# A change to a kernel

A Trainium2 kernel in raw Bass. Each change is traced through the code before it is run; then its result is given, and at the end why.

## The inputs

From the reference program:

~~~python
kernel_name = 'mk_adaln_ffn_d1_seqx_r4_19da4c'
_drawn_inputs = setup_inputs
def setup_inputs(seed: int=0):
    np.random.seed(seed)
    _w = jnp.asarray
    def _rec_inputs():
        import jax
        import jax.numpy as jnp
        _rk = jax.random.key(seed)
        x = -7.109e-05 + 0.9999 * jax.random.normal(jax.random.fold_in(_rk, 1), (32, 64, 512), jnp.float32)
        _lenS = 64 - jax.random.randint(jax.random.fold_in(_rk, 7), (32,), 0, max(1, 64 // 4) + 1, jnp.int32)
        _lenS2 = 64 - jax.random.randint(jax.random.fold_in(_rk, 8), (32,), 0, max(1, 64 // 4) + 1, jnp.int32)
        itok_B_1_198 = jax.random.randint(jax.random.fold_in(_rk, 11), (32,), 1, 199, jnp.int32)
        return (x, itok_B_1_198)
    x, itok_B_1_198 = _rec_inputs()
    def _L0_cond_setup():
        import jax, jax.numpy as jnp
        import numpy as np
        B, C, T = (128, 64, 512)
        S, D = (200, 64)
        key = jax.random.key(seed)
        k1, k2, k3 = jax.random.split(key, 3)
        x = jax.random.normal(k1, (B, C, T), dtype=jnp.float32)
        conditions = jax.random.randint(k2, (B,), 0, S, dtype=jnp.int64)
        weights = jax.random.normal(k3, (S, C, D), dtype=jnp.float32) / jnp.sqrt(jnp.float32(C))
        return {'x': x, 'conditions': conditions, 'weights': weights}
    _L0_cond_all = _L0_cond_setup()
    _L0_cond_in = {k: v for k, v in _L0_cond_all.items() if k in ('weights',)}
    del _L0_cond_all
    def _L0_ffn_setup():
        import jax, jax.numpy as jnp
        import numpy as np
        HID = 512
        N_EXP = 32
        F_EXP = 192
        TOP_K = 6
        F_SH = 384
        B, S = (1, 256)
        key = jax.random.key(seed)
        ks = jax.random.split(key, 8)
        s = 0.02
        return {'hidden_states': jax.random.normal(ks[0], (B, S, HID), dtype=jnp.float32), 'gate_w': jax.random.normal(ks[1], (HID, N_EXP), dtype=jnp.float32) * s, 'wg': jax.random.normal(ks[2], (N_EXP, HID, F_EXP), dtype=jnp.float32) * s, 'wu': jax.random.normal(ks[3], (N_EXP, HID, F_EXP), dtype=jnp.float32) * s, 'wd': jax.random.normal(ks[4], (N_EXP, F_EXP, HID), dtype=jnp.float32) * s, 'sg': jax.random.normal(ks[5], (HID, F_SH), dtype=jnp.float32) * s, 'su': jax.random.normal(ks[6], (HID, F_SH), dtype=jnp.float32) * s, 'sd': jax.random.normal(ks[7], (F_SH, HID), dtype=jnp.float32) * s}
    _L0_ffn_all = _L0_ffn_setup()
    _L0_ffn_in = {k: v for k, v in _L0_ffn_all.items() if k in ('gate_w', 'wg', 'wu', 'wd', 'sg', 'su', 'sd')}
    del _L0_ffn_all
    return {'x': x, 'itok_B_1_198': itok_B_1_198, 'L0_cond_weights': _L0_cond_in['weights'], 'L0_ffn_gate_w': _L0_ffn_in['gate_w'], 'L0_ffn_wg': _L0_ffn_in['wg'], 'L0_ffn_wu': _L0_ffn_in['wu'], 'L0_ffn_wd': _L0_ffn_in['wd'], 'L0_ffn_sg': _L0_ffn_in['sg'], 'L0_ffn_su': _L0_ffn_in['su'], 'L0_ffn_sd': _L0_ffn_in['sd']}
def setup_inputs(seed=0):
    import zlib
    import numpy as np
    out = dict(_drawn_inputs(seed))
    spreads = {}
    factors = {'L0_ffn_gate_w': 5.004, 'L0_ffn_wg': 4.595, 'L0_ffn_wu': 4.495, 'L0_ffn_wd': 4.503}
    for name, (base, spread) in spreads.items():
        noise = np.random.default_rng([zlib.crc32(name.encode()), seed]).standard_normal(out[name].shape)
        drawn = base * np.exp(spread * noise) if base else spread * noise
        out[name] = jnp.asarray(drawn.astype(out[name].dtype))
    for name, factor in factors.items():
        out[name] = (out[name] * factor).astype(out[name].dtype)
    return out
~~~

## The kernel

This version passes the check below. Parts that the changes do not touch are left out, as marked.

~~~python
import concourse.bass as bass
from concourse import mybir
from contextlib import ExitStack
def adaln_moe_kernel(
    nc: bass.Bass,
    x: bass.AP,
    conditions: bass.AP,
    cond_weights: bass.AP,
    gate_w: bass.AP,
    wg: bass.AP,
    wu: bass.AP,
    wd: bass.AP,
    sg: bass.AP,
    su: bass.AP,
    sd: bass.AP,
    out: bass.AP,
):
    fp32 = mybir.dt.float32
    fp32r = mybir.dt.float32r
    bf16 = mybir.dt.bfloat16
    i32 = mybir.dt.int32
    u32 = mybir.dt.uint32
    ALU = mybir.AluOpType
    ACT = mybir.ActivationFunctionType
    AX = mybir.AxisListType.X
    ds = bass.ds
    P = 128
    B, C, H = x.shape
    S = cond_weights.shape[0]
    E, _, F = wg.shape
    FS = sg.shape[1]
    T = B * C
    NT = T // P
    HC = H // P
    FC = 2
    FP = F // FC
    SC = FS // P
    TOPK = 6
    TILES = T * TOPK // P + E
    ROW = H + E
    GT = 4
    NG = NT // GT
    STEPS = NG * SC
    RING = 4
    SPLIT_AHEAD = 2
    WGU, WD = HC * 2 * F, FC * H
    UNROLL = 4
    ROUNDS = TILES // UNROLL
    LAG = 2
    HOTS = 4
    SETS = TOPK * NT // HOTS
    HOT_STEP = 4
    HOT_SETS = SETS // (STEPS - HOT_STEP)
    POOL_HOTS = 3
    EQUAL_ABOVE = 16.635532
    rows_d = nc.dram_tensor("rows", [T + P, ROW], fp32).ap()
    sums_d = [nc.dram_tensor(f"sum{n}", [T + P, H], fp32).ap() for n in range(2)]
# ... lines 58 to 61 left out
    with ctx:
        def sb(name, shape, dt=fp32):
            return ctx.enter_context(nc.sbuf_tensor(name, shape, dt))
        def sem(name):
            return ctx.enter_context(nc.semaphore(name))
        SGU, SD, HID = HC * 2 * FS, SC * H, SC * GT * P
        arena = sb("arena", [P, 2 * (HC * T + SGU + SD + HID)], fp32r)
        def region(at, n):
            return arena[:, at:at + n]
        at = 0
# ... lines 72 to 80 left out
        ring = region(0, RING * 2 * (WGU + WD)).rearrange("p (r s n) -> p r s n", r=RING, s=2)
        at = RING * 2 * (WGU + WD)
        rowT = [region(at + n * 2 * H, 2 * H).rearrange("p (b c t) -> p b c t", b=2, c=HC) for n in range(2)]
        at += 4 * H
        assert sgu_at < at <= sd_at
        at = sd_at
        actT = [arena[0:FP, at + n * 2 * FC * P:at + (n + 1) * 2 * FC * P]
                .rearrange("p (b c t) -> p b c t", b=2, c=FC) for n in range(2)]
        raw = sb("raw", [P, 2 * (WGU + WD)])
        raw_sgu = raw[:, 0:SGU].rearrange("p (c f) -> p c f", c=HC)
        raw_sd = raw[:, SGU:SGU + SD].rearrange("p (c h) -> p c h", c=SC)
        raw_ring = raw.rearrange("p (r n) -> p r n", r=2)
# ... lines 93 to 100 left out
        hid_f = sb("hid_f", [P, 2, GT * P])
# ... lines 102 to 121 left out
        before = sb("before", [P, P], bf16)
        ones = sb("ones", [P, P], bf16)
        ident = sb("ident", [P, P])
# ... lines 125 to 145 left out
        to_idx = [sb(f"to_idx{s}", [P, 1], i32) for s in range(UNROLL)]
        hot = sb("hot", [P, E])
        weight = sb("weight", [P, 2])
        act_sb = sb("act_sb", [P, 2, F])
        bank = [ctx.enter_context(nc.psum_tensor(f"bank{i}", [P, 512], fp32)) for i in range(8)]
        Y_PS, YT_PS, LOGIT_PS = (bank[0], bank[1]), (bank[2], bank[3]), (bank[4], bank[5])
        RANK_PS, SMALL_PS, EXPERT_PS, SLOT_PS = bank[5], bank[6], bank[6], bank[5]
        SG_PS, SU_PS, SD_PS = (bank[0], bank[1]), (bank[2], bank[3]), (bank[4], bank[7])
        XT_PS, GU_PS, AT_PS, D_PS = ((bank[2 * n], bank[2 * n + 1]) for n in range(4))
        cond_in = sem("cond_in")
        x_in = [sem(f"x_in{n}") for n in range(2)]
        mix_in = [sem(f"mix_in{n}") for n in range(NG)]
        gate_in = sem("gate_in")
        shared_in = sem("shared_in")
        expert_in = [sem(f"expert_in{n}") for n in range(2)]
        experts_loaded = sem("experts_loaded")
# ... lines 162 to 211 left out
        gu_hi_set = sem("gu_hi_set")
        gu_lo_set = sem("gu_lo_set")
        d_hi_set = sem("d_hi_set")
        d_lo_set = sem("d_lo_set")
# ... lines 216 to 221 left out
        silu_set = sem("silu_set")
        act_set = sem("act_set")
        actT_done = sem("actT_done")
        actT_hi_set = sem("actT_hi_set")
        actT_lo_set = sem("actT_lo_set")
        down_done = sem("down_done")
# ... lines 228 to 233 left out
        def over_tiles(engine, step):
            for s in range(UNROLL):
                step(0, s, False)
            last_round = load_last_round(engine)
            with engine.Fori(1, ROUNDS - 1) as q:
                with engine.If(q < last_round):
                    for s in range(UNROLL):
                        step(q, s, False)
            for s in range(UNROLL):
                step(last_round, s, True)
            return last_round
        def load_last_round(engine):
            engine.wait_ge(tables_set, 1)
            return engine.snap(engine.value_load(rounds_between_i[0:1, 0:1], min_val=0, max_val=ROUNDS - 2) + 1)
        def tile(q, s):
            q, s = q + s // UNROLL, s % UNROLL
            return q * UNROLL + s, q, s
        def first(j, n):
            return isinstance(j, int) and j < n
        def adds_before(q, s):
            return q * 2 + s // 2
        def load_mix(engine, first_tile, tiles):
            engine.wait_ge(cond_in, 16)
            _, which = nc.values_load_multi_w_load_instructions(
                cond_sb[0:1, 2 * first_tile:2 * (first_tile + tiles)], engines=[engine.engine],
                min_val=0, max_val=S - 1)
            for k, c in enumerate(which):
                i, h = first_tile + k // 2, k % 2
                engine.dma_start(mix[h * C:(h + 1) * C, i, h * C:(h + 1) * C],
                                 cond_weights[ds(c, 1)].rearrange("s c d -> (s c) d")).then_inc(mix_in[i // GT], 16)
        SHARED_PIECES = [(n, min(512, SGU + SD - n)) for n in range(0, SGU + SD, 512)]
        SHARED_FROM = NT - len(SHARED_PIECES)
        def shared_piece(n, size):
            assert n + size <= SGU or n >= SGU
            if n < SGU:
                split = [region(sgu_at + part * SGU + n, size) for part in range(2)]
            else:
                split = [region(sd_at + part * SD + n - SGU, size) for part in range(2)]
            return raw[:, n:n + size], split[0], split[1]
        def gate_up_parts(e):
            return expert_parts(e, P, 0, WGU)
        def down_parts(e):
            return expert_parts(e, FP, WGU, WD)
        def expert_parts(e, p, n, size):
            return (raw_ring[0:p, ds(e % 2, 1), n:n + size].rearrange("p r n -> p (r n)"),
                    ring[0:p, ds(e % RING, 1), 0, n:n + size].rearrange("p r n -> p (r n)"),
                    ring[0:p, ds(e % RING, 1), 1, n:n + size].rearrange("p r n -> p (r n)"))
        @block.sync
        def _(sp):
            def load_x(g):
                sp.dma_start(x_sb[:, g % 2, :, :], x_v[:, GT * g:GT * g + GT, :]).then_inc(x_in[g % 2], 16)
            sp.dma_start(cond_sb[:, :], conditions.rearrange("(o b) -> o b", o=1)).then_inc(cond_in, 16)
            load_x(0)
            sp.dma_start(gate[:, :, :], gate_w.rearrange("(c p) e -> p c e", p=P)).then_inc(gate_in, 16)
            load_mix(sp, GT // 2, GT // 2)
            sp.wait_ge(mix_in[0], 16 * 2 * GT)
            load_x(1)
            for i in range(NT):
                sp.wait_ge(y_copied, i + 1)
# ... lines 293 to 308 left out
                .then_inc(inits_stored, 16)
            def load_expert(e, s):
                gu = raw_ring[:, s, 0:WGU].rearrange("p (c f) -> p c f", c=HC)
                down = raw_ring[0:FP, s, WGU:WGU + WD].rearrange("p (c h) -> p c h", c=FC)
                sp.dma_start(gu[:, :, 0:F], wg[ds(e, 1)].rearrange("e (c p) f -> p (e c) f", p=P))\
                    .then_inc(expert_in[s], 16)
                sp.dma_start(gu[:, :, F:2 * F], wu[ds(e, 1)].rearrange("e (c p) f -> p (e c) f", p=P))\
                    .then_inc(expert_in[s], 16)
                sp.dma_start(down, wd[ds(e, 1)].rearrange("e (c p) h -> p (e c) h", p=FP))\
                    .then_inc(expert_in[s], 16)
            sp.wait_ge(shared_lo_set, len(SHARED_PIECES))
            for e in range(2):
                load_expert(e, e)
            for e in range(2):
                sp.wait_ge(expert_in[e], 3 * 16)
                sp.sem_inc(experts_loaded, 1)
            for g in range(NG):
                for i in range(GT * g, GT * g + GT):
                    sp.wait_ge(s_sum_set, i + 1)
                    sp.dma_start(sums_d[0][i * P:(i + 1) * P, :], s_sum[:, i % 2, :]).then_inc(s_stored[i % 2], 16)
                if g < NG - 2:
                    load_x(g + 2)
                if g == 2:
                    sp.wait_ge(combine_set, 1)
                    sp.dma_start(rows_d[0:T, H:ROW].rearrange("(i p) e -> p i e", p=P), combine)\
                        .then_inc(combine_stored, 16)
            with sp.Fori(1, E // 2) as q:
                for s in range(2):
                    sp.wait_ge(gu_lo_set, q * 2 + s - 1)
                    sp.wait_ge(d_lo_set, q * 2 + s - 1)
                    load_expert(q * 2 + s, s)
                    sp.wait_ge(expert_in[s], (q + 1) * (3 * 16))
                    sp.sem_inc(experts_loaded, 1)
            last_round = load_last_round(sp)
            for n in range(2):
                sp.wait_ge(added[n], (last_round + 1) * (16 * UNROLL // 2))
            sp.wait_ge(d_lo_set, E)
            def load_sums(g):
                if g >= 2:
                    sp.wait_ge(out_stored[g % 2], 16 * (g // 2))
                second = raw_ring[:, g % 2, 0:GT * H].rearrange("p (i h) -> p i h", h=H)
                sp.dma_start(x_sb[:, g % 2, :, :], sums_v[0][:, GT * g:GT * g + GT, :]).then_inc(sums_in[g % 2], 16)
                sp.dma_start(second, sums_v[1][:, GT * g:GT * g + GT, :]).then_inc(sums_in[g % 2], 16)
# ... lines 352 to 358 left out
            for n in range(2):
                sp.wait_ge(out_stored[n], 16 * NG // 2)
        @block.gpsimd
        def _(pool):
            nc.gpsimd.memset(mix[0:C, :, C:P], 0.0).then_inc(mix_zero, 1)
            nc.gpsimd.memset(ident[:, :], 0.0).then_inc(pool_c, 1)
            nc.gpsimd.memset(ones[:, :], 1.0).then_inc(pool_c, 1)
            pool.wait_ge(pool_c, 2)
# ... lines 367 to 379 left out
            for n, size in SHARED_PIECES:
                whole, hi, lo = shared_piece(n, size)
                pool.wait_ge(shared_hi_set, n // 512 + 1)
                nc.gpsimd.tensor_tensor(lo, whole, hi.bitcast(fp32), ALU.subtract).then_inc(shared_lo_set, 1)
            pool.wait_ge(slot_part_set, 1)
            for n in range(SETS):
# ... lines 386 to 398 left out
            def gather(q, s):
                j, q, s = tile(q, s)
                if not first(j, UNROLL):
                    pool.wait_ge(rowT_done, j - UNROLL + 1)
                    pool.wait_ge(weight_set, j - UNROLL + 1)
                    pool.sem_inc(slots_freed, 1)
                nc.gpsimd.tensor_copy(from_idx[s][:, :], slot_token[:, ds(j, 1)]).then_inc(from_idx_set, 1)
                pool.wait_ge(from_idx_set, j + 1)
                pool.sem_inc(gathers_begun, 1)
                pool.indirect_dma_start(
                    out=row[:, s, :], out_offset=None, in_=rows_d,
                    in_offset=bass.IndirectOffsetOnAxis(ap=from_idx[s][:, 0:1], axis=0)).then_inc(row_in[s], 16)
            def scatter(q, s):
                j, q, s = tile(q, s)
                if not first(j, 2):
                    pool.wait_ge(added[s % 2], adds_before(q, s) * 16)
                    pool.sem_inc(adds_ended, 1)
                nc.gpsimd.tensor_copy(to_idx[s][:, :], slot_token[:, ds(j, 1)]).then_inc(to_idx_set, 1)
                pool.wait_ge(to_idx_set, j + 1)
                pool.wait_ge(result_set, j + 1)
                pool.sem_inc(adds_begun, 1)
                pool.indirect_dma_start(
                    out=sums_d[s % 2], out_offset=bass.IndirectOffsetOnAxis(ap=to_idx[s][:, 0:1], axis=0),
                    in_=result[s], in_offset=None, compute_op=ALU.add).then_inc(added[s % 2], 16)
            def step(q, s, last):
                j = q * UNROLL + s
                if not last:
                    gather(q, s + UNROLL)
                if not first(j, LAG):
                    scatter(q, s - LAG)
# ... lines 429 to 436 left out
        def _(act):
            load_mix(act, 0, GT // 2)
            def yT_high(i):
                act.wait_ge(yT_whole_set, i + 1)
                nc.scalar.copy(yT[0][:, :, i * P:(i + 1) * P], yT_whole[:, i % 2, :, :])\
                    .then_inc(yT_hi_set, 1)
            for i in range(NT):
                act.wait_ge(y_done, i + 1)
                if i >= 4:
                    act.wait_ge(y_stored[i % 4], 16 * (i // 4))
                    act.wait_ge(yT_done, i - 3)
                nc.scalar.copy(y_sb[:, i % 4, :], Y_PS[i % 2][:, :]).then_inc(y_copied, 1)
                if i >= 1:
                    yT_high(i - 1)
                if i >= SHARED_FROM:
                    act.wait_ge(shared_in, 48)
                    whole, hi, _ = shared_piece(*SHARED_PIECES[i - SHARED_FROM])
                    nc.scalar.copy(hi, whole).then_inc(shared_hi_set, 1)
            yT_high(NT - 1)
            act.wait_ge(ranked, NT)
            nc.scalar.activation(score, logit, ACT.Sigmoid).then_inc(scored, 1)
            for n in range(STEPS):
                g, f = n // SC, n % SC
                act.wait_ge(sg_done, n + 1)
                if n >= 2:
                    act.wait_ge(hid_lo_set, n - 1)
                nc.scalar.activation(hid_f[:, n % 2, :], SG_PS[n % 2][:, :], ACT.Silu).then_inc(s_silu_set, 1)
                act.wait_ge(hid_set, n + 1)
                if g >= 1:
                    act.wait_ge(sd_done, GT * g)
                nc.scalar.copy(hid[0][:, f, :], hid_f[:, n % 2, :]).then_inc(hid_hi_set, 1)
            def gate_up_high(e):
                whole, hi, _ = gate_up_parts(e)
                nc.scalar.copy(hi, whole).then_inc(gu_hi_set, 1)
            def down_high(e):
                whole, hi, _ = down_parts(e)
                nc.scalar.copy(hi, whole).then_inc(d_hi_set, 1)
            def rowT_high(q, s):
                j, q, s = tile(q, s)
                act.wait_ge(rowT_done, j + 1)
                if not first(j, 2):
                    act.wait_ge(gu_done, j - 1)
                nc.scalar.copy(rowT[0][:, s % 2, :, :], XT_PS[s % 2].rearrange("p (c t) -> p c t", c=HC))\
                    .then_inc(rowT_hi_set, 1)
            def store_result(q, s):
                j, q, s = tile(q, s)
                act.wait_ge(down_done, j + 1)
                if not first(j, UNROLL):
                    act.wait_ge(added[s % 2], (adds_before(q, s) - 1) * 16)
                nc.scalar.copy(result[s], D_PS[s % 2][:, :]).then_inc(result_set, 1)
            def actT_high(q, s):
                j, q, s = tile(q, s)
                act.wait_ge(actT_done, j + 1)
                if not first(j, 2):
                    act.wait_ge(down_done, j - 1)
                nc.scalar.copy(actT[0][:, s % 2, :, :],
                               AT_PS[s % 2][0:FP, 0:FC * P].rearrange("p (c t) -> p c t", c=FC))\
                    .then_inc(actT_hi_set, 1)
            def step(q, s, last):
                j = q * UNROLL + s
                act.wait_ge(gu_done, j + 1)
                if not first(j, 2):
                    act.wait_ge(actT_done, j - 1)
                nc.scalar.activation(act_sb[:, s % 2, :], GU_PS[s % 2][:, 0:F], ACT.Silu).then_inc(silu_set, 1)
                if not first(j, 1):
                    actT_high(q, s - 1)
                if not (last and s + 2 >= UNROLL):
                    rowT_high(q, s + 2)
                e = act.value_load(to_split_i[0:1, ds(j, 1)], min_val=0, max_val=E - 1)
                with act.If(e > 0):
                    act.wait_ge(experts_loaded, e + 1)
                    act.wait_ge(gu_done, j + 1)
                    act.sem_inc(splits_begun, 1)
                    gate_up_high(e)
                if not first(j, 2):
                    store_result(q, s - 2)
                with act.If(e > 0):
                    if not first(j, 2):
                        act.wait_ge(down_done, j - 1)
                        act.sem_inc(splits_begun, 1)
                    down_high(e)
            act.wait_ge(su_done, STEPS)
            for e in range(SPLIT_AHEAD):
                act.wait_ge(experts_loaded, e + 1)
                gate_up_high(e)
                down_high(e)
# ... lines 523 to 531 left out
        def _(dve):
            nc.vector.memset(mix[C:P, :, 0:C], 0.0).then_inc(mix_zero, 1)
            chain = [0]
            def link(ins):
                chain[0] += 1
                ins.then_inc(dve_c, 1)
                dve.wait_ge(dve_c, chain[0])
            def subtract(lo, whole, hi):
                return nc.vector.tensor_tensor(lo, whole, hi.bitcast(fp32), ALU.subtract)
            def transposed(i):
                dve.wait_ge(yT_done, i + 1)
                if i >= 2:
                    dve.wait_ge(logits_done, i - 1)
                nc.vector.tensor_copy(yT_whole[:, i % 2, :, :], YT_PS[i % 2].rearrange("p (c t) -> p c t", c=HC))\
                    .then_inc(yT_whole_set, 1)
            def yT_low(i):
                dve.wait_ge(yT_hi_set, i + 1)
                subtract(yT[1][:, :, i * P:(i + 1) * P], yT_whole[:, i % 2, :, :], yT[0][:, :, i * P:(i + 1) * P])\
                    .then_inc(yT_lo_set, 1)
            def rank_experts(i):
                dve.wait_ge(logits_done, i + 1)
                nc.vector.tensor_scalar(logit[:, i, :], LOGIT_PS[i % 2][:, 0:E], EQUAL_ABOVE, None, ALU.min)\
                    .then_inc(logits_copied, 1)
                dve.wait_ge(logits_copied, i + 1)
                link(nc.vector.max(best[:, i, :], logit[:, i, :]))
                nc.vector.max_index(best_i[:, i, :], best[:, i, :], logit[:, i, :]).then_inc(ranked, 1)
# ... lines 558 to 581 left out
            def count_tiles():
                dve.wait_ge(count_done, 1)
                link(nc.vector.tensor_copy(count[:, :], SMALL_PS[0:E, 0:1]))
                link(nc.vector.tensor_scalar(steps_lt[:, :], steps[:, :], count[:, 0:1], None, ALU.is_lt))
                link(nc.vector.tensor_reduce(count[:, :], steps_lt[:, :], AX, ALU.add))
                link(nc.vector.tensor_scalar(tiles_f[:, :], count[:, :], 1.0, None, ALU.add))
                nc.vector.tensor_copy(tiles_b[:, :], tiles_f[:, 0:1].to_broadcast([E, P])).then_inc(tiles_set, 1)
            def first_tiles():
                dve.wait_ge(first_done, 1)
                link(nc.vector.tensor_copy(first_col[:, :], SMALL_PS[0:E, 1:2]))
                nc.vector.tensor_copy(total[:, :], SMALL_PS[0:1, 2:3])
                link(nc.vector.tensor_copy(first_row[:, :], SMALL_PS[:, 32:32 + E]))
                nc.vector.tensor_scalar(reached[:, :], iota_j[0:E, :], first_col[:, 0:1], None, ALU.is_ge)\
                    .then_inc(first_copied, 1)
                dve.wait_ge(rank_done, 1)
                link(nc.vector.scalar_tensor_tensor(
                    slot, first_row[:, :].rearrange("p (o e) -> p o e", o=1).to_broadcast([P, NT, E]), float(P),
                    RANK_PS.rearrange("p (i e) -> p i e", e=E), ALU.mult, ALU.add))
            def slots_of_choices(choices):
                for k in choices:
                    link(nc.vector.tensor_tensor(picked[:, :, :], chosen[:, k, :, :], slot, ALU.mult))
                    link(nc.vector.tensor_reduce(slot_k[:, k, :], picked[:, :, :], AX, ALU.add))
            def slot_parts():
                link(nc.vector.tensor_copy(slot_i[:, :, :], slot_k[:, :, :]))
                nc.vector.tensor_scalar(slot_part_i[:, 0, :, :], slot_i[:, :, :], P - 1, None, ALU.bitwise_and)
                link(nc.vector.tensor_scalar(slot_part_i[:, 1, :, :], slot_i[:, :, :], P.bit_length() - 1, None,
                                             ALU.logical_shift_right))
                nc.vector.tensor_copy(slot_part[:, :, :, :], slot_part_i[:, :, :, :]).then_inc(slot_part_set, 1)
# ... lines 610 to 625 left out
            def weights():
                dve.wait_ge(scored, 1)
                dve.wait_ge(mask_set, 1)
                link(nc.vector.tensor_tensor(score, mask[:, :, :], score, ALU.mult))
                link(nc.vector.tensor_reduce(wsum[:, :], score, AX, ALU.add))
                link(nc.vector.tensor_scalar(wsum[:, :], wsum[:, :], 1e-20, None, ALU.add))
                link(nc.vector.reciprocal(wrec[:, :], wsum[:, :]))
                nc.vector.tensor_tensor(combine, score, wrec[:, :].rearrange("p (i o) -> p i o", o=1)
                                        .to_broadcast([P, NT, E]), ALU.mult).then_inc(combine_set, 1)
# ... lines 635 to 651 left out
            def add_x(i):
                g = i // GT
                if i % GT == 0:
                    dve.wait_ge(x_in[g % 2], 16 * (NG // 2 + g // 2 + 1))
                dve.wait_ge(sd_done, i + 1)
                if i >= 2:
                    dve.wait_ge(s_stored[i % 2], 16 * (i // 2))
                nc.vector.tensor_tensor(s_sum[:, i % 2, :], SD_PS[i % 2][:, :], x_sb[:, g % 2, i % GT, :],
                                        ALU.add).then_inc(s_sum_set, 1)
            for n in range(4):
                dve.wait_ge(y_stored[n], 16 * NT // 4)
            for n in range(STEPS):
# ... lines 664 to 666 left out
                nc.vector.tensor_tensor(hid_f[:, n % 2, :], hid_f[:, n % 2, :], SU_PS[n % 2][:, :],
                                        ALU.mult).then_inc(hid_set, 1)
                hot_sets = range((n + 1 - HOT_STEP) * HOT_SETS, (n + 2 - HOT_STEP) * HOT_SETS)
                if n + 1 < HOT_STEP or n + 1 == STEPS:
# ... lines 671 to 680 left out
                dve.wait_ge(hid_hi_set, n + 1)
                subtract(hid[1][:, f, :], hid_f[:, n % 2, :], hid[0][:, f, :]).then_inc(hid_lo_set, 1)
                for routing in between.get(n, []):
                    routing()
# ... lines 685 to 690 left out
                                           ALU.add, ALU.add).then_inc(slots_set, 1)
            def gate_up_low(e):
                dve.wait_ge(gu_hi_set, e + 1)
                whole, hi, lo = gate_up_parts(e)
                subtract(lo, whole, hi).then_inc(gu_lo_set, 1)
            def down_low(e):
                dve.wait_ge(d_hi_set, e + 1)
                whole, hi, lo = down_parts(e)
                subtract(lo, whole, hi).then_inc(d_lo_set, 1)
            def weigh(q, s):
                j, q, s = tile(q, s)
                dve.wait_ge(row_in[s], (q + 1) * 16)
                if not first(j, 2):
                    dve.wait_ge(act_set, j - 1)
                if not first(j, 1):
                    dve.wait_ge(weight_set, j)
                nc.vector.scalar_tensor_tensor(
                    hot[:, :], iota_e[:, :], tile_expert[:, ds(j + 1, 1)], row[:, s, H:ROW],
                    ALU.is_equal, ALU.mult, accum_out=weight[:, s % 2:s % 2 + 1]).then_inc(weight_set, 1)
            def rowT_low(q, s):
                j, q, s = tile(q, s)
                dve.wait_ge(rowT_hi_set, j + 1)
                subtract(rowT[1][:, s % 2, :, :], XT_PS[s % 2].rearrange("p (c t) -> p c t", c=HC),
                         rowT[0][:, s % 2, :, :]).then_inc(rowT_lo_set, 1)
            split_at = {}
            def to_split_at(j):
                return dve.value_load(to_split_i[0:1, ds(j, 1)], min_val=0, max_val=E - 1)
            def actT_low(q, s):
                j, q, s = tile(q, s)
                dve.wait_ge(actT_hi_set, j + 1)
                subtract(actT[1][:, s % 2, :, :], AT_PS[s % 2][0:FP, 0:FC * P].rearrange("p (c t) -> p c t", c=FC),
                         actT[0][:, s % 2, :, :]).then_inc(actT_lo_set, 1)
            def step(q, s, last):
                j = q * UNROLL + s
                dve.wait_ge(silu_set, j + 1)
                dve.wait_ge(weight_set, j + 1)
                nc.vector.scalar_tensor_tensor(
                    act_sb[:, s % 2, :], act_sb[:, s % 2, :], weight[:, s % 2:s % 2 + 1], GU_PS[s % 2][:, F:2 * F],
                    ALU.mult, ALU.mult).then_inc(act_set, 1)
                if not first(j, 1):
                    actT_low(q, s - 1)
                if not (last and s + 2 >= UNROLL):
                    rowT_low(q, s + 2)
                    weigh(q, s + 2)
                if first(j, 1):
                    gate_up_low(1)
                    down_low(1)
                if not first(j, 1):
                    e = split_at[s - 1] if s else to_split_at(j - 1)
                    with dve.If(e > 0):
                        down_low(e)
                e = to_split_at(j)
                with dve.If(e > 0):
                    gate_up_low(e)
                if s < UNROLL - 1:
                    split_at[s] = e
# ... lines 747 to 764 left out
        def _(pe):
            def three_passes(out_ps, operands):
                terms = [(st[a], mv[b]) for st, mv in operands for a, b in ((0, 0), (0, 1), (1, 0))]
                for n, (st, mv) in enumerate(terms):
                    last = nc.tensor.matmul(out_ps, st, mv, start=(n == 0), stop=(n == len(terms) - 1))
                return last
            def y_transposes(i):
                pe.wait_ge(y_copied, i + 1)
                if i >= 2:
                    pe.wait_ge(yT_whole_set, i - 1)
                for c in range(HC):
                    last = nc.tensor.transpose(YT_PS[i % 2][:, c * P:(c + 1) * P], y_sb[:, i % 4, c * P:(c + 1) * P],
                                               ident[:, :])
                last.then_inc(yT_done, 1)
            def logits(i):
                pe.wait_ge(yT_whole_set, i + 1)
                if i >= 2:
                    pe.wait_ge(logits_copied, i - 1)
                for c in range(HC):
                    last = nc.tensor.matmul(LOGIT_PS[i % 2][:, 0:E], yT_whole[:, i % 2, c, :], gate[:, c, :],
                                            start=(c == 0), stop=(c == HC - 1))
                last.then_inc(logits_done, 1)
            pe.wait_ge(mix_zero, 2)
            pe.wait_ge(consts, 1)
            pe.wait_ge(gate_in, 16)
            for i in range(NT):
                if i % GT == 0:
                    g = i // GT
                    pe.wait_ge(mix_in[g], 16 * 2 * GT)
                    pe.wait_ge(x_in[g % 2], 16 * (g // 2 + 1))
                if i >= 2:
                    pe.wait_ge(y_copied, i - 1)
# ... lines 797 to 805 left out
            def count_and_rank():
                pe.wait_ge(consts, 7)
                pe.wait_ge(mask_set, 1)
                for i in range(NT):
                    last = nc.tensor.matmul(SMALL_PS[0:E, 0:1], mask[:, i, :], ones[:, 0:1],
                                            start=(i == 0), stop=(i == NT - 1))
                last.then_inc(count_done, 1)
                nc.tensor.matmul(RANK_PS[:, :], before[:, :], mask[:, :, :].rearrange("p i e -> p (i e)"),
                                 start=True, stop=False)
                for i in range(NT - 1):
                    last = nc.tensor.matmul(RANK_PS[:, (i + 1) * E:NT * E], ones[:, :],
                                            mask[:, i:i + 1, :].to_broadcast([P, NT - 1 - i, E]),
                                            start=False, stop=(i == NT - 2))
                last.then_inc(rank_done, 1)
            def first_tiles():
                pe.wait_ge(tiles_set, 1)
                nc.tensor.matmul(SMALL_PS[0:E, 1:2], before[0:E, 0:E], tiles_b[:, 0:1], start=True, stop=True)
                nc.tensor.matmul(SMALL_PS[0:1, 2:3], tiles_b[:, 0:1], ones[0:E, 0:1], start=True, stop=True)
                nc.tensor.matmul(SMALL_PS[:, 32:32 + E], tiles_b[:, :], before[0:E, 0:E], start=True, stop=True)\
                    .then_inc(first_done, 1)
            def experts_of_tiles():
                pe.wait_ge(first_copied, 1)
                nc.tensor.matmul(EXPERT_PS[:, 64:64 + TILES], ones[0:E, :], reached[:, :], start=True, stop=True)\
                    .then_inc(expert_done, 1)
            def find_tokens(n):
                pe.wait_ge(place_hots_set, n + 1)
                pe.wait_ge(tile_hots_set, n + 1)
                for h in range(HOTS):
                    last = nc.tensor.matmul(SLOT_PS[:, 0:TILES], hots[:, n % 2, h, 0, :], hots[:, n % 2, h, 1, :],
                                            start=(n == 0 and h == 0), stop=(n == SETS - 1 and h == HOTS - 1))
                last.then_inc(found_done, 1)
            def shared_product(n, ps, at, done):
                g, f = n // SC, n % SC
                three_passes(ps[n % 2][:, :], [
                    ([w[:, c, at + f * P:at + (f + 1) * P] for w in sgu],
                     [y[:, c, g * GT * P:(g + 1) * GT * P] for y in yT]) for c in range(HC)]).then_inc(done, 1)
            def shared_down(g, before_tile={}):
                pe.wait_ge(hid_lo_set, SC * (g + 1))
                for i in range(GT * g, GT * g + GT):
                    if i in before_tile:
                        before_tile[i]()
                    if i >= 2:
                        pe.wait_ge(s_sum_set, i - 1)
                    t = i % GT
                    three_passes(SD_PS[i % 2][:, :], [
                        ([h[:, f, t * P:(t + 1) * P] for h in hid], [w[:, f, :] for w in sdw])
                        for f in range(SC)]).then_inc(sd_done, 1)
            def row_transposes(q, s):
                j, q, s = tile(q, s)
                pe.wait_ge(row_in[s], (q + 1) * 16)
                if not first(j, 2):
                    pe.wait_ge(rowT_lo_set, j - 1)
                for c in range(HC):
                    last = nc.tensor.transpose(XT_PS[s % 2][:, c * P:(c + 1) * P], row[:, s, c * P:(c + 1) * P],
                                               ident[:, :])
                last.then_inc(rowT_done, 1)
            pe.wait_ge(shared_lo_set, len(SHARED_PIECES))
            amid = {1: [count_and_rank]}
            between = {1: [first_tiles], 2: [experts_of_tiles]}
# ... lines 865 to 886 left out
            def expert_of(j):
                return pe.value_load(tile_expert_i[0:1, ds(j, 1)], min_val=0, max_val=E - 1)
            def gate_and_up(q, s, e):
                j, q, s = tile(q, s)
                pe.wait_ge(gu_lo_set, e + 1)
                pe.wait_ge(rowT_lo_set, j + 1)
                if not first(j, 2):
                    pe.wait_ge(act_set, j - 1)
                three_passes(GU_PS[s % 2][:, 0:2 * F], [
                    ([r[:, s % 2, c, :] for r in rowT],
                     [ring[:, ds(e % RING, 1), part, c * 2 * F:(c + 1) * 2 * F].rearrange("p r f -> p (r f)")
                      for part in range(2)]) for c in range(HC)]).then_inc(gu_done, 1)
            def down(q, s, e):
                j, q, s = tile(q, s)
                pe.wait_ge(d_lo_set, e + 1)
                pe.wait_ge(actT_lo_set, j + 1)
                if not first(j, 2):
                    pe.wait_ge(result_set, j - 1)
                three_passes(D_PS[s % 2][:, :], [
                    ([a[:, s % 2, c, :] for a in actT],
                     [ring[0:FP, ds(e % RING, 1), part, WGU + c * H:WGU + (c + 1) * H].rearrange("p r h -> p (r h)")
                      for part in range(2)]) for c in range(FC)]).then_inc(down_done, 1)
            def act_transposes(q, s):
                j, q, s = tile(q, s)
                pe.wait_ge(act_set, j + 1)
                if not first(j, 2):
                    pe.wait_ge(actT_lo_set, j - 1)
                for c in range(FC):
                    last = nc.tensor.transpose(AT_PS[s % 2][0:FP, c * P:(c + 1) * P],
                                               act_sb[:, s % 2, c * FP:(c + 1) * FP], ident[:, :])
                last.then_inc(actT_done, 1)
            experts = {}
            def step(q, s, last):
                j = q * UNROLL + s
                experts[s] = expert_of(j)
                gate_and_up(q, s, experts[s])
                if first(j, 1):
                    pe.wait_ge(s_sum_set, NT)
                if not first(j, 1):
                    act_transposes(q, s - 1)
                if not (last and s + 2 >= UNROLL):
                    row_transposes(q, s + 2)
                if not first(j, 2):
                    down(q, s - 2, experts[s - 2] if s >= 2 else expert_of(j - 2))
# ... lines 931 to 934 left out
_INS = ['x', 'itok_B_1_198', 'L0_cond_weights', 'L0_ffn_gate_w', 'L0_ffn_wg', 'L0_ffn_wu', 'L0_ffn_wd',
        'L0_ffn_sg', 'L0_ffn_su', 'L0_ffn_sd']
def kernel(**inputs):
# ... lines 938 to 943 left out
    for name in _INS:
        a = _np.ascontiguousarray(inputs[name])
        arrays[f"in_{name}"] = a
        args.append(nc.dram_tensor(f"in_{name}", a.shape, _mybir.dt.from_np(a.dtype), kind="ExternalInput").ap())
    shape = inputs['x'].shape
    args.append(nc.dram_tensor("out_0", shape, _mybir.dt.float32, kind="ExternalOutput").ap())
# ... lines 950 to 953 left out
~~~

## The check

Each version is built for the chip and then run in the instruction-level simulator with its race detector on. The run must end, and the outputs must be finite and agree with the reference within bounds. A version can fail by a data race, a semaphore race, a deadlock, NaN or inf, wrong values, a read of memory that it has not written, or a refusal by the build. The simulator fills memory that was never written with NaN and refuses most reads of bytes that still belong to an earlier tile.

## Change 1, to the kernel above

~~~diff
--- before.py
+++ after.py
@@ -32,8 +32,7 @@
     T = B * C
     NT = T // P
     HC = H // P
-    FC = 2
-    FP = F // FC
+    FB = F - P
     SC = FS // P
     TOPK = 6
     TILES = T * TOPK // P + E
@@ -43,7 +42,8 @@
     STEPS = NG * SC
     RING = 4
     SPLIT_AHEAD = 2
-    WGU, WD = HC * 2 * F, FC * H
+    WGU, WD = HC * 2 * F, 2 * H
+    EXPERT_DMAS = 5
     UNROLL = 4
     ROUNDS = TILES // UNROLL
     LAG = 2
@@ -84,8 +84,9 @@
         at += 4 * H
         assert sgu_at < at <= sd_at
         at = sd_at
-        actT = [arena[0:FP, at + n * 2 * FC * P:at + (n + 1) * 2 * FC * P]
-                .rearrange("p (b c t) -> p b c t", b=2, c=FC) for n in range(2)]
+        actT = [region(at + n * 2 * 2 * P, 2 * 2 * P).rearrange("p (b c t) -> p b c t", b=2, c=2)
+                for n in range(2)]
+        assert 2 * FB == P and 2 * 2 * 2 * 2 * P <= 2 * SD
         raw = sb("raw", [P, 2 * (WGU + WD)])
         raw_sgu = raw[:, 0:SGU].rearrange("p (c f) -> p c f", c=HC)
         raw_sd = raw[:, SGU:SGU + SD].rearrange("p (c h) -> p c h", c=SC)
@@ -154,7 +155,7 @@
         XT_PS, GU_PS, AT_PS, D_PS = ((bank[2 * n], bank[2 * n + 1]) for n in range(4))
         cond_in = sem("cond_in")
         x_in = [sem(f"x_in{n}") for n in range(2)]
-        mix_in = [sem(f"mix_in{n}") for n in range(NG)]
+        mix_in = [sem(f"mix_in{n}") for n in range(NT // 2)]
         gate_in = sem("gate_in")
         shared_in = sem("shared_in")
         expert_in = [sem(f"expert_in{n}") for n in range(2)]
@@ -260,7 +261,7 @@
             for k, c in enumerate(which):
                 i, h = first_tile + k // 2, k % 2
                 engine.dma_start(mix[h * C:(h + 1) * C, i, h * C:(h + 1) * C],
-                                 cond_weights[ds(c, 1)].rearrange("s c d -> (s c) d")).then_inc(mix_in[i // GT], 16)
+                                 cond_weights[ds(c, 1)].rearrange("s c d -> (s c) d")).then_inc(mix_in[i // 2], 16)
         SHARED_PIECES = [(n, min(512, SGU + SD - n)) for n in range(0, SGU + SD, 512)]
         SHARED_FROM = NT - len(SHARED_PIECES)
         def shared_piece(n, size):
@@ -270,14 +271,10 @@
             else:
                 split = [region(sd_at + part * SD + n - SGU, size) for part in range(2)]
             return raw[:, n:n + size], split[0], split[1]
-        def gate_up_parts(e):
-            return expert_parts(e, P, 0, WGU)
-        def down_parts(e):
-            return expert_parts(e, FP, WGU, WD)
-        def expert_parts(e, p, n, size):
-            return (raw_ring[0:p, ds(e % 2, 1), n:n + size].rearrange("p r n -> p (r n)"),
-                    ring[0:p, ds(e % RING, 1), 0, n:n + size].rearrange("p r n -> p (r n)"),
-                    ring[0:p, ds(e % RING, 1), 1, n:n + size].rearrange("p r n -> p (r n)"))
+        def raw_at(e, n, size, p=slice(0, P)):
+            return raw_ring[p, ds(e % 2, 1), n:n + size].rearrange("p r n -> p (r n)")
+        def ring_at(e, part, n, size, p=slice(0, P)):
+            return ring[p, ds(e % RING, 1), part, n:n + size].rearrange("p r n -> p (r n)")
         @block.sync
         def _(sp):
             def load_x(g):
@@ -286,7 +283,8 @@
             load_x(0)
             sp.dma_start(gate[:, :, :], gate_w.rearrange("(c p) e -> p c e", p=P)).then_inc(gate_in, 16)
             load_mix(sp, GT // 2, GT // 2)
-            sp.wait_ge(mix_in[0], 16 * 2 * GT)
+            for n in range(GT // 2):
+                sp.wait_ge(mix_in[n], 4 * 16)
             load_x(1)
             for i in range(NT):
                 sp.wait_ge(y_copied, i + 1)
@@ -309,21 +307,32 @@
                 .then_inc(inits_stored, 16)
             def load_expert(e, s):
                 gu = raw_ring[:, s, 0:WGU].rearrange("p (c f) -> p c f", c=HC)
-                down = raw_ring[0:FP, s, WGU:WGU + WD].rearrange("p (c h) -> p c h", c=FC)
                 sp.dma_start(gu[:, :, 0:F], wg[ds(e, 1)].rearrange("e (c p) f -> p (e c) f", p=P))\
                     .then_inc(expert_in[s], 16)
                 sp.dma_start(gu[:, :, F:2 * F], wu[ds(e, 1)].rearrange("e (c p) f -> p (e c) f", p=P))\
                     .then_inc(expert_in[s], 16)
-                sp.dma_start(down, wd[ds(e, 1)].rearrange("e (c p) h -> p (e c) h", p=FP))\
-                    .then_inc(expert_in[s], 16)
+                down = wd[ds(e, 1)].rearrange("e f h -> (e f) h")
+                sp.dma_start(raw_ring[:, s, WGU:WGU + H], down[0:P, :]).then_inc(expert_in[s], 16)
+                for half in range(2):
+                    sp.dma_start(raw_ring[half * FB:(half + 1) * FB, s, WGU + H:WGU + WD], down[P:F, :])\
+                        .then_inc(expert_in[s], 16)
             sp.wait_ge(shared_lo_set, len(SHARED_PIECES))
             for e in range(2):
                 load_expert(e, e)
             for e in range(2):
-                sp.wait_ge(expert_in[e], 3 * 16)
+                sp.wait_ge(expert_in[e], EXPERT_DMAS * 16)
+                sp.sem_inc(experts_loaded, 1)
+            def next_expert(e, s):
+                sp.wait_ge(gu_lo_set, e - 1)
+                sp.wait_ge(d_lo_set, e - 1)
+                load_expert(e, s)
+            def announce(q, s):
+                sp.wait_ge(expert_in[s], (q + 1) * (EXPERT_DMAS * 16))
                 sp.sem_inc(experts_loaded, 1)
             for g in range(NG):
                 for i in range(GT * g, GT * g + GT):
+                    if i == NT - 2:
+                        next_expert(2, 0)
                     sp.wait_ge(s_sum_set, i + 1)
                     sp.dma_start(sums_d[0][i * P:(i + 1) * P, :], s_sum[:, i % 2, :]).then_inc(s_stored[i % 2], 16)
                 if g < NG - 2:
@@ -332,13 +341,13 @@
                     sp.wait_ge(combine_set, 1)
                     sp.dma_start(rows_d[0:T, H:ROW].rearrange("(i p) e -> p i e", p=P), combine)\
                         .then_inc(combine_stored, 16)
-            with sp.Fori(1, E // 2) as q:
+            announce(1, 0)
+            next_expert(3, 1)
+            announce(1, 1)
+            with sp.Fori(2, E // 2) as q:
                 for s in range(2):
-                    sp.wait_ge(gu_lo_set, q * 2 + s - 1)
-                    sp.wait_ge(d_lo_set, q * 2 + s - 1)
-                    load_expert(q * 2 + s, s)
-                    sp.wait_ge(expert_in[s], (q + 1) * (3 * 16))
-                    sp.sem_inc(experts_loaded, 1)
+                    next_expert(q * 2 + s, s)
+                    announce(q, s)
             last_round = load_last_round(sp)
             for n in range(2):
                 sp.wait_ge(added[n], (last_round + 1) * (16 * UNROLL // 2))
@@ -466,11 +475,11 @@
                     act.wait_ge(sd_done, GT * g)
                 nc.scalar.copy(hid[0][:, f, :], hid_f[:, n % 2, :]).then_inc(hid_hi_set, 1)
             def gate_up_high(e):
-                whole, hi, _ = gate_up_parts(e)
-                nc.scalar.copy(hi, whole).then_inc(gu_hi_set, 1)
+                nc.scalar.copy(ring_at(e, 0, 0, WGU), raw_at(e, 0, WGU)).then_inc(gu_hi_set, 1)
             def down_high(e):
-                whole, hi, _ = down_parts(e)
-                nc.scalar.copy(hi, whole).then_inc(d_hi_set, 1)
+                nc.scalar.copy(ring_at(e, 0, WGU, WD), raw_at(e, WGU, WD))
+                upper = slice(FB, P)
+                nc.scalar.copy(ring_at(e, 1, WGU + H, H, upper), raw_at(e, WGU + H, H, upper)).then_inc(d_hi_set, 1)
             def rowT_high(q, s):
                 j, q, s = tile(q, s)
                 act.wait_ge(rowT_done, j + 1)
@@ -489,8 +498,7 @@
                 act.wait_ge(actT_done, j + 1)
                 if not first(j, 2):
                     act.wait_ge(down_done, j - 1)
-                nc.scalar.copy(actT[0][:, s % 2, :, :],
-                               AT_PS[s % 2][0:FP, 0:FC * P].rearrange("p (c t) -> p c t", c=FC))\
+                nc.scalar.copy(actT[0][:, s % 2, :, :], AT_PS[s % 2][:, 0:2 * P].rearrange("p (c t) -> p c t", c=2))\
                     .then_inc(actT_hi_set, 1)
             def step(q, s, last):
                 j = q * UNROLL + s
@@ -691,12 +699,12 @@
                                            ALU.add, ALU.add).then_inc(slots_set, 1)
             def gate_up_low(e):
                 dve.wait_ge(gu_hi_set, e + 1)
-                whole, hi, lo = gate_up_parts(e)
-                subtract(lo, whole, hi).then_inc(gu_lo_set, 1)
+                subtract(ring_at(e, 1, 0, WGU), raw_at(e, 0, WGU), ring_at(e, 0, 0, WGU)).then_inc(gu_lo_set, 1)
             def down_low(e):
                 dve.wait_ge(d_hi_set, e + 1)
-                whole, hi, lo = down_parts(e)
-                subtract(lo, whole, hi).then_inc(d_lo_set, 1)
+                for n, p in ((WGU, slice(0, P)), (WGU + H, slice(0, FB))):
+                    last = subtract(ring_at(e, 1, n, H, p), raw_at(e, n, H, p), ring_at(e, 0, n, H, p))
+                last.then_inc(d_lo_set, 1)
             def weigh(q, s):
                 j, q, s = tile(q, s)
                 dve.wait_ge(row_in[s], (q + 1) * 16)
@@ -718,8 +726,9 @@
             def actT_low(q, s):
                 j, q, s = tile(q, s)
                 dve.wait_ge(actT_hi_set, j + 1)
-                subtract(actT[1][:, s % 2, :, :], AT_PS[s % 2][0:FP, 0:FC * P].rearrange("p (c t) -> p c t", c=FC),
-                         actT[0][:, s % 2, :, :]).then_inc(actT_lo_set, 1)
+                subtract(actT[1][:, s % 2, 0, :], AT_PS[s % 2][:, 0:P], actT[0][:, s % 2, 0, :])
+                upper = actT[0][FB:P, s % 2, 1, :]
+                subtract(upper, AT_PS[s % 2][FB:P, P:2 * P], upper).then_inc(actT_lo_set, 1)
             def step(q, s, last):
                 j = q * UNROLL + s
                 dve.wait_ge(silu_set, j + 1)
@@ -788,9 +797,10 @@
             pe.wait_ge(consts, 1)
             pe.wait_ge(gate_in, 16)
             for i in range(NT):
+                if i % 2 == 0:
+                    pe.wait_ge(mix_in[i // 2], 4 * 16)
                 if i % GT == 0:
                     g = i // GT
-                    pe.wait_ge(mix_in[g], 16 * 2 * GT)
                     pe.wait_ge(x_in[g % 2], 16 * (g // 2 + 1))
                 if i >= 2:
                     pe.wait_ge(y_copied, i - 1)
@@ -902,18 +912,24 @@
                 pe.wait_ge(actT_lo_set, j + 1)
                 if not first(j, 2):
                     pe.wait_ge(result_set, j - 1)
-                three_passes(D_PS[s % 2][:, :], [
-                    ([a[:, s % 2, c, :] for a in actT],
-                     [ring[0:FP, ds(e % RING, 1), part, WGU + c * H:WGU + (c + 1) * H].rearrange("p r h -> p (r h)")
-                      for part in range(2)]) for c in range(FC)]).then_inc(down_done, 1)
+                hi, lo = (a[:, s % 2, 0, :] for a in actT)
+                rest = actT[0][:, s % 2, 1, :]
+                operands = [(hi, ring_at(e, 0, WGU, H)), (hi, ring_at(e, 1, WGU, H)), (lo, ring_at(e, 0, WGU, H)),
+                            (rest, ring_at(e, 1, WGU + H, H)),
+                            (rest[0:FB, :], ring_at(e, 0, WGU + H, H, slice(0, FB)))]
+                for n, (st, mv) in enumerate(operands):
+                    last = nc.tensor.matmul(D_PS[s % 2][:, :], st, mv, start=(n == 0), stop=(n == len(operands) - 1))
+                last.then_inc(down_done, 1)
             def act_transposes(q, s):
                 j, q, s = tile(q, s)
                 pe.wait_ge(act_set, j + 1)
                 if not first(j, 2):
                     pe.wait_ge(actT_lo_set, j - 1)
-                for c in range(FC):
-                    last = nc.tensor.transpose(AT_PS[s % 2][0:FP, c * P:(c + 1) * P],
-                                               act_sb[:, s % 2, c * FP:(c + 1) * FP], ident[:, :])
+                act = act_sb[:, s % 2, :]
+                nc.tensor.transpose(AT_PS[s % 2][:, 0:P], act[:, 0:P], ident[:, :])
+                last = nc.tensor.transpose(
+                    AT_PS[s % 2][:, P:2 * P],
+                    act[:, P:F].rearrange("p (o f) -> p o f", o=1).to_broadcast([P, 2, FB]), ident[:, :])
                 last.then_inc(actT_done, 1)
             experts = {}
             def step(q, s, last):
~~~

### Trace

1. The diff in order.
 - Constants: `FC`, `FP` go; `FB = F - P` = 64; `WD = 2 * H` = 1024 as before; `EXPERT_DMAS = 5`.
 - `actT`: 128 partitions instead of 96, same columns.
 - `mix_in`: 8 semaphores, one per two tiles, not 4.
 - `raw_at`, `ring_at` replace the parts helpers.
 - sp: `load_expert` issues 5 DMAs; expert 2 is loaded at `i == NT - 2`; the loop starts at 2.
 - ACT: `down_high` is two copies; `actT_high` reads [:, 0:256] of AT_PS (banks 4, 5).
 - DVE: `down_low` is two subtracts; `actT_low` is two, one in place.
 - PE: mix waits, `down` with 5 matmuls, `act_transposes` with a broadcast second operand.

2. Sizes. T=2048, NT=16, HC=4, F=192, H=512, WGU=1536, STEPS=12. A ring slot is 2*(1536+1024)=5120 columns, four make 20480, and rowT adds 2048: 22528. The assert `sgu_at < at <= sd_at` has the same inputs as before. Each actT region is 512 columns; 2048 <= 3072 and 2*64 == 128 hold. No buffer grows. With the printed lines, no remaining use of `FC` or `FP` is seen.

3. mix_in. `load_mix(act, 0, 2)` gives 4 DMAs on `mix_in[0]`, 64. `load_mix(sp, 2, 2)` gives 64 on `mix_in[1]`. sp waits 64 on both before `load_x(1)`. PE waits `mix_in[i // 2]` for 64 at i=0,2,...,14, so tiles 2k and 2k+1 are covered before their matmuls. The loads of tiles 4 to 15 are in left-out lines, but they go through `load_mix`'s index if they use it. Each full count means all four landed.

4. Expert loads. `down` is [192, 512]. Rows 0..127 go to columns 1536:2048, and rows 128..191 go to partitions 0..63 and again to 64..127 of columns 2048:2560. All 128 partitions of the down block are written. Five increments of 16 give 80. Expert 0 is waited at 80, expert 2 at `(1+1)*80`=160, expert 31 at 16*80=1280. Can expert 2's increments help expert 0's wait? No: sp passes `sp.wait_ge(expert_in[e], EXPERT_DMAS * 16)` before issuing expert 2.

5. Does the early `next_expert(2, 0)` deadlock? sp has stored tiles 0..13, then waits for `gu_lo_set` >= 1 and `d_lo_set` >= 1. DVE `add_x(14)` needs `s_stored[0]` 112, seven even tiles 0..12; `add_x(15)` needs 112 on odd tiles 1..13. Both are met. The combine store was issued at g=2. ACT splits expert 0 after `su_done` 12 and `experts_loaded` 1, and neither needs tile 14 stored. Where DVE calls the low split of expert 0 is left out, as are the waits of the pool before its first gathers; the printed dependencies contain no cycle. After the stores, `announce(1, 0)` raises `experts_loaded` to 3. `next_expert(3, 1)` waits for 2, met by `gate_up_low(1)` and `down_low(1)` in DVE's step 0. That step needs PE's `gu_done` 1, which needs `gu_lo_set` 1 and rows; PE's `s_sum_set` wait for 16 is met by `add_x(15)`. In the loop, q=2 s=0 waits for 3, and the last waits for 30: the same sequence as before.

6. Raw reuse. Expert 2 overwrites raw slot 0. `d_lo_set` 1 follows `d_hi_set` 1, which sits on ACT's second copy. Is the first copy complete by then? The Trainium skill's PSUM page gives ScalarE and VectorE queues as strict FIFO, and the increment is on the later instruction of that queue. The two copies write different bytes, with no read after write between them. `down_low` likewise carries its increment on the second subtract. `load_sums` waits for `d_lo_set` E, so it also follows ACT's new reads.

7. Ring contents. ACT writes part 0, columns 1536:2560, all partitions: hi of rows 0..127, then hi of rows 128..191 twice. It writes part 1, partitions 64..127, second block: hi again. DVE writes part 1 first block on all partitions (lo), and second block on 0..63 (lo). The ACT and DVE writes of part 1 are disjoint, in the second block by partition. Every byte PE reads is written. The slot was freed for part 0 by `act.wait_ge(down_done, j - 1)` before `down_high`; the part 1 write has that same wait ahead of it. For experts 0 and 1 the ring overlays yT, and `act.wait_ge(su_done, STEPS)` follows all readers, since PE matmuls complete in order.

8. Transposes. The first writes AT_PS[:, 0:128] from act columns 0..127. The second reads columns 128..191 twice as [128, 2, 64], giving 128 output partitions where p and p+64 are equal, at columns 128:256. Is a step-0 three-dimensional AP legal? The SBUF page of the Trainium skill has dim 0 as partitions and later dims as element steps, so hardware reads can repeat. Partition step is intact. Dtypes are as before. Whether the builder compares shapes by rank is unseen; this is the residual risk. Output is 512 bytes per partition in one bank. Nothing accumulates between the two.

9. AT_PS partitions 96..127 are new. Bank 4 was SD_PS; the first act transpose comes after `pe.wait_ge(s_sum_set, NT)`, so SD reads are finished. Bank 5's final reads are in left-out routing lines, and the quadrants already in use had the same order. Reuse waits for `actT_lo_set` j-1, whose DVE instruction follows the ACT read.

10. actT_low. The first subtract writes actT[1] block 0. The second reads PSUM partitions 64..127, columns 128:256, and actT[0] partitions 64..127 block 1, and writes that same place: whole minus hi = lo. ACT finished hi, by `dve.wait_ge(actT_hi_set, j + 1)`. Elementwise in place with identical addresses is sound; `tensor_tensor` has no two-port mode, so the partial-overlap warning does not apply. Both inputs start in quadrant 2, and only one is in SBUF. The two instructions are independent. The output is fp32r, so rounding is kept. The next ACT write at j+2 waits for `down_done` j+1, after PE's wait on `actT_lo_set`.
 actT first overlays sdw: PE reaches act_transposes(0) only after the shared work is done, so partitions 96..127 are free too.

11. Down product. hi·hi, hi·lo, lo·hi over rows 0..127. `rest` × part 1: partitions 0..63 give act hi × w lo, and 64..127 give act lo × w hi. `rest[0:64]` × part 0 lower gives hi × hi. That is exactly three passes for 192 rows. The last has K=64 on both operands, starting at 0. Start is set on n=0 and stop on n=4, one bank, 512 columns. The K=128 and K=64 matmuls share row groups 0 and 1. Could they be different row tiles colliding in one bank? The TensorE page says matmuls start and complete in order, and a K=64 operation at partition 0 needs rows that the previous one occupies. SMALL_PS also takes K=128, then K=32 matmuls, in one bank. `actT[1]` block 1 is unwritten, but `lo` takes only index 0.

12. Weighing. No certain fault is found. The riskiest new access is the in-place `upper` read by PE as part of `rest`; `pe.wait_ge(actT_lo_set, j + 1)` closes it. What remains possible is a refusal of the broadcast transpose operand, or a cycle through left-out lines at the early expert load. The forecast is a pass.

Verdict before the run: it passes the check (chance of passing: 80 in 100).

### Result

The version was refused by the build.

~~~text
AssertionError: matmul: the stationary operand (lhsT) lowers to [[384, 128], [0, 2], [1, 64]], which must be a [K, M] pattern with exactly one free dimension (got 3 dims including the partition dim); slice or rearrange lhsT so its free dims merge (the compiler back end: "RHS AP can only have one free dimension")
  line 947, in _: last_round = over_tiles(pe, step)
  line 237, in over_tiles: step(0, s, False)
  line 942, in step: act_transposes(q, s - 1)
  line 930, in act_transposes: last = nc.tensor.transpose(
~~~

## Trying a fix

The build refuses the second transpose in `act_transposes`. Its data operand is the stationary one, and `to_broadcast([P, 2, FB])` lowers it to [[384, 128], [0, 2], [1, 64]]: 384 is the row of `act_sb`, 2 * 192, over 128 partitions, then two repeats at step 0, then 64 columns. A step of 0 cannot merge with the step of 1, so two free dimensions remain where one is allowed. The changed line itself sets this off; the first transpose has one run. A repair can supply the same 64 rows on PSUM partitions 0..63 and 64..127 from single-run operands. Two transposes of `act[:, P:F]`, one per half, do that here; storing the copy in `act_sb` would need more SBUF and another VectorE write. The other new stationary operands, `hi`, `lo` and `rest`, are single runs.

~~~diff
--- before.py
+++ after.py
@@ -928,7 +928,7 @@
                 act = act_sb[:, s % 2, :]
                 nc.tensor.transpose(AT_PS[s % 2][:, 0:P], act[:, 0:P], ident[:, :])
-                last = nc.tensor.transpose(
-                    AT_PS[s % 2][:, P:2 * P],
-                    act[:, P:F].rearrange("p (o f) -> p o f", o=1).to_broadcast([P, 2, FB]), ident[:, :])
+                for half in range(2):
+                    last = nc.tensor.transpose(AT_PS[s % 2][half * FB:(half + 1) * FB, P:2 * P], act[:, P:F],
+                                               ident[:, :])
                 last.then_inc(actT_done, 1)
             experts = {}
~~~

Each transpose now has a [128, 64] stationary operand with one free dimension, and together they fill all 128 partitions of the second block. Matmuls complete in order, so `actT_done` on the last covers all three; its count stays one per tile. The new risk is the output starting at partition 64, a column tile not used in the printed lines, which the builder must derive. The later K = 64 matmul and early expert load also remain untested. A pass is likely. Chance of passing: 77 in 100.

The patched version was refused by the build.

~~~text
DOES NOT COMPILE: (Matmult: I-5551)Source Kernel "kernel:"File "kernel.py",line 931 [INTERNAL_ERROR] [NCC_IBIR151] PSUM partition on transpose matrix multiplication outputs must be 0, got partition 64 instead!
[cut]
~~~

### A second try, on top of the first

The first cause was right: the stationary operand is no longer refused. The patch fell short, since the new message says the output of a transpose must start at PSUM partition 0 and got 64. That is `half * FB` at `half` 1, 1 * 64, in the patched `act_transposes`. The half at 0 satisfies the rule. A repair can fill partitions 64..127 with rows 128..191 from a transpose whose output starts at 0. The window `act[:, FB:F]` is columns 64..191, 128 in one run: it puts 128..191 on partitions 64..127 and 64..127 on partitions 0..63. A second transpose of `act[:, P:F]` then overwrites partitions 0..63 with 128..191. This needs no SBUF and no semaphore. The first block's transpose already starts at 0.

~~~diff
--- before.py
+++ after.py
@@ -928,7 +928,6 @@
                 act = act_sb[:, s % 2, :]
                 nc.tensor.transpose(AT_PS[s % 2][:, 0:P], act[:, 0:P], ident[:, :])
-                for half in range(2):
-                    last = nc.tensor.transpose(AT_PS[s % 2][half * FB:(half + 1) * FB, P:2 * P], act[:, P:F],
-                                               ident[:, :])
+                nc.tensor.transpose(AT_PS[s % 2][:, P:2 * P], act[:, FB:F], ident[:, :])
+                last = nc.tensor.transpose(AT_PS[s % 2][0:FB, P:2 * P], act[:, P:F], ident[:, :])
                 last.then_inc(actT_done, 1)
             experts = {}
~~~

All three transposes now start at partition 0 with one free dimension, and after the last one partitions p and p + 64 of the second block are equal. The new risk is the overwrite of 0..63: both writes come from TensorE in program order, a transpose replaces rather than adds, and `actT_done` sits on the last. The build had not reached the simulator, so the early expert load and the in-place subtract could still hide a fault. Chance of passing: 82 in 100.

The patched version passed the check.

The run confirms the repair: the build accepts all three transposes and the check passes, though nothing was run on a chip. It cures the fault and keeps the five-matmul `down`; it adds one TensorE instruction per tile to the two transposes of change 1. "a transpose replaces rather than adds" is too general: the PSUM page says so of 1- and 2-byte elements, while these are fp32, so the overwrite rests on the instruction's first flag. The printed lines do not show how `nc.tensor.transpose` sets that flag; the support for it is that the outputs agreed with the reference in a simulator that follows the written-bits of PSUM.

## Why change 1 failed

The builder lowers a transpose to a matmul with the data as lhsT, and the rule in the first message is that lhsT is a `[K, M]` pattern whose free dimensions merge into one. The refusal falls in `step(0, 1, False)`, the first step that calls `act_transposes(q, s - 1)`. The second run gave another rule, which only the first try's patch broke: the output of a transpose starts at PSUM partition 0.

Before the change both rules held. Each transpose read `act_sb[:, s % 2, c * FP:(c + 1) * FP]`, one run of 96 columns, and wrote `AT_PS[s % 2][0:FP, ...]`. Nothing had to stand twice, so neither a repeat in the operand nor an output in the upper partitions was needed.

On a chip. The build refuses this version, so no program exists and nothing reaches a chip.

The trace in hindsight. Step 8 went wrong. It asked whether the three-dimensional pattern is legal and answered with the SBUF page's general account of operands: "hardware reads can repeat. Partition step is intact." That does not settle the stationary operand of a matmul. The step then set the matter aside as "residual risk". Step 12 named a refusal of this operand as possible and still forecast a pass, which the verdict put at 80. Neither step lowered the pattern.

The TensorE page says a transpose is a matmul with the data as one operand and identity as the other, so the role of this operand was the thing to settle. In the printed kernel the broadcast `mask[:, i:i + 1, :].to_broadcast([P, NT - 1 - i, E])` stands in the moving position, while the printed stationary operands are single runs, such as `tiles_b[:, :]`, which DVE fills with a stored broadcast. That contrast pointed to the risk.

Step 9's reason for bank 5 rested on left-out lines and "the same order"; the patched version reached the simulator, which reported no race there.

To carry over. When a change puts a sliced, broadcast or rearranged view into a transpose's data operand or a matmul's lhsT, write out its lowered [step, count] list and check that the free dimensions merge into one; a step-0 repeat in front of a run longer than one element does not merge. Check too that a transpose's output starts at PSUM partition 0.
